# A change to a kernel

A Trainium2 kernel in raw Bass. Each change is traced through the code before it is run; then its result is given, and at the end why.

## The inputs

From the reference program:

~~~python
kernel_name = 'mk_gnn_preln_d1_gnn_r8_7d2c9c'
~~~

The reference program's inputs, by name, type and shape:

~~~text
x: float32 [6250, 128]
src: int32 [100000]
dst: int32 [100000]
edge_type_8: int32 [100000]
node_type_8: int32 [6250]
L0_gnn_Wk: float32 [2, 8, 128, 128]
L0_gnn_Wq: float32 [2, 8, 128, 128]
L0_gnn_Wv: float32 [2, 8, 128, 128]
L0_gnn_Wa: float32 [2, 8, 128, 128]
L0_gnn_pri: float32 [2, 8, 8]
L0_gnn_Watt: float32 [2, 8, 8, 16, 16]
L0_gnn_Wmsg: float32 [2, 8, 8, 16, 16]
L0_gnn_skip: float32 [2, 8]
L0_gnn_ln_g: float32 [2, 128]
L0_gnn_ln_b: float32 [2, 128]
L0_gnn_Wff: float32 [128, 128]
L0_gnn_bff: float32 [128]
~~~

## The kernel

This version passes the check below. Parts that the changes do not touch are left out, as marked.

~~~python
import concourse.bass as bass
from concourse import mybir
from contextlib import ExitStack
F32 = mybir.dt.float32
BF16 = mybir.dt.bfloat16
I32 = mybir.dt.int32
ALU = mybir.AluOpType
ACT = mybir.ActivationFunctionType
AX = mybir.AxisListType
P = 128
N = 6250
E = 100000
D = 128
H = 8
HS = D // H
TN = 8
R = 8
L = 2
NT = 50
NP = NT * P
G = 14
GH = G * H
B = 56
U = 4
T = B * G
EP = T * P
Q = 112
K7 = T // Q
W = K7 * P
NB = 16
BIG = 1e30
# ... lines 32 to 42 left out
def constants(nc, sb, sem):
    c = {}
    c["ident"] = sb("ident", [P, P])
    c["row"] = sb("row_iota", [P, P])
    c["before"] = sb("before", [P, P])
    c["ones"] = sb("ones", [P, P])
    c["tile_mask"] = sb("tile_mask", [GH, G])
    c["head_of_row"] = sb("head_of_row", [GH, H])
# ... lines 51 to 56 stand in the diff
        def _(pool):
# ... lines 58 to 64 stand in the diff
            g.affine_select(out=c["before"][:, :], in_=one[:, :], compare_op=ALU.is_ge, fill=0.0, base=-1,
                            pattern=[[1, P]], channel_multiplier=-1).then_inc(made, 1)
            g.affine_select(out=c["head_of_feature"][:, :], in_=one[0:H, :], compare_op=ALU.is_ge, fill=0.0,
# ... lines 68 to 81 stand in the diff
                                    c["ident"][0:GH, 0:GH].rearrange("p (g h) -> p h g", h=H),
                                    axis=AX.X, op=ALU.add).then_inc(copied, 1)
    return c
def edge_lists(nc, sem, dst, src, etype, edge_dst, edge_key, unsorted):
    full = E // W
    rest = E - full * W
    loaded, filled, keyed, stored, counted, summed = (sem(f"lists_{x}") for x in (
        "loaded", "filled", "keyed", "stored", "counted", "summed"))
    with ExitStack() as st:
        sb = lambda n, s, d=F32: st.enter_context(nc.sbuf_tensor(n, s, d))
# ... lines 92 to 94 left out
        ps = st.enter_context(nc.psum_tensor("l_ps", [1, 1], F32))
# ... lines 96 to 131 left out
def edge_sort(nc, c, sem, edge_dst, edge_key, unsorted, slots):
    s = Signals(sem, "sort")
    C1, C2 = 10, 6
    with ExitStack() as st:
        sb = lambda n, sh, d=F32: st.enter_context(nc.sbuf_tensor(f"s_{n}", sh, d))
        dst, key = sb("dst", [P, T], I32), sb("key", [P, T], I32)
        dstf, number = sb("dstf", [P, T]), sb("number", [P, T])
        after, diag, same = sb("after", [P, P]), sb("diag", [P, P]), sb("same", [P, P])
        zero, count, run = sb("zero", [P, NT]), sb("count", [P, NT]), sb("run", [P, NT])
        col, rank, total, held, place = (sb(n, [P, 1]) for n in ("col", "rank", "total", "held", "place"))
        idx, key_c, to, to1 = (sb(n, [P, 1], I32) for n in ("idx", "key_c", "to", "to1"))
        ps = st.enter_context(nc.psum_tensor("s_ps", [P, P], F32))
# ... lines 144 to 150 left out
        with nc.Block() as block:
# ... lines 152 to 168 left out
                    def then(ins, wait=True):
                        k[0] += 1
                        ins.then_inc(s["dv"], 1)
                        if wait:
                            dve.wait_ge(s["dv"], at + k[0])
# ... lines 174 to 178 left out
                    then(v.tensor_tensor(after[:, :], after[:, :], c["ident"][:, :], ALU.subtract))
# ... lines 180 to 186 left out
                        then(v.tensor_scalar(diag[:, :], c["ident"][:, :], col[:, 0:1], None, ALU.mult))
# ... lines 188 to 220 left out
                    nc.tensor.matmul(ps1[:, :], c["before"][:, :], run[:, NT - 1:NT], start=True, stop=True).then_inc(s["pe"], 1)
            @block.gpsimd
            def _(pool):
                g = nc.gpsimd
                at = lambda ap: bass.IndirectOffsetOnAxis(ap=ap[:, 0:1], axis=0)
                def ready():
                    pool.sem_inc(s["go"], 1)
                with where_unsorted(pool):
# ... lines 229 to 241 left out
                    with pool.Fori(0, T) as t:
# ... lines 243 to 247 left out
                        g.indirect_dma_start(out=edge_dst.rearrange("(e o) -> e o", o=1), out_offset=at(to1), in_=idx[:, :],
                                             in_offset=None).then_inc(s["put"], 16)
                        g.indirect_dma_start(out=edge_key.rearrange("(e o) -> e o", o=1), out_offset=at(to), in_=key_c[:, :],
                                             in_offset=None).then_inc(s["put"], 16)
                        pool.wait_ge(s["put"], (t * 2 + T + 2) * 16)
                        ready()
                    pool.wait_ge(s["put"], 16 * 3 * T)
                    ready()
def edge_tables(nc, c, sem, x, ntype, edge_dst, edge_key, tab, scratch):
    s = Signals(sem, "tables")
    with ExitStack() as st:
        sb = lambda n, sh, d=F32: st.enter_context(nc.sbuf_tensor(n, sh, d))
        cur, prev, key, lo_i, hi_i = (sb(f"e_{n}", [Q, W], I32) for n in ("cur", "prev", "key", "lo_i", "hi_i"))
        start, cid, rank, keyf, lo, hi = (sb(f"e_{n}", [Q, W]) for n in ("start", "cid", "rank", "keyf", "lo", "hi"))
        base, w0 = sb("e_base", [Q, 1]), sb("e_w0", [Q, K7])
        w0_i = sb("e_w0_i", [Q, K7], I32)
# ... lines 264 to 273 stand in the diff
        xr = sb("e_xr", [P, NT, XW])
        ps_t = [st.enter_context(nc.psum_tensor(f"e_ps_t{u}", [P, K7 + 1, P], F32)) for u in range(2)]
        ps_h = st.enter_context(nc.psum_tensor("e_ps_h", [P, NT], F32))
        ps_s = st.enter_context(nc.psum_tensor("e_ps_s", [P, 256], F32))
# ... lines 278 to 284 stand in the diff
                sp.dma_start(cur[:, :], edge_dst[1:EP + 1].rearrange("(p w) -> p w", w=W)).then_inc(s["loaded"], 16)
                sp.dma_start(prev[:, :], edge_dst[0:EP].rearrange("(p w) -> p w", w=W)).then_inc(s["loaded"], 16)
                sp.dma_start(key[:, :], edge_key.rearrange("(p w) -> p w", w=W)).then_inc(s["loaded"], 16)
# ... lines 288 to 294 left out
                w0_d = scratch["w0"].rearrange("(b s) -> b s", s=NB)
                with nc.allow_non_contiguous_dma(reason="a few words, once"):
                    sp.dma_start(w0_d[:, 0:K7], w0_i[0:Q:2, :]).then_inc(s["stored"], 16)
                    sp.dma_start(w0_d[:, K7:G], w0_i[1:Q:2, :]).then_inc(s["stored"], 16)
                    sp.dma_start(w0_d[:, G:NB], w0_i[0:Q:2, 0:NB - G]).then_inc(s["stored"], 16)
# ... lines 300 to 306 stand in the diff
                rank_d = scratch["rank"].rearrange("(b g o e) -> g o b e", g=G, e=P, o=1)
                for g in range(G):
                    sp.dma_start(lrb[g * H:(g + 1) * H, :, :], rank_d[g].to_broadcast([H, B, P])).then_inc(s["lrb_in"], 16)
                sp.wait_ge(s["rows_in"], 48)
            @block.vector
            def _(dve):
                v = nc.vector
                n = [0]
                def did(ins):
                    ins.then_inc(s["dv"], 1)
                    n[0] += 1
                def then(ins):
                    did(ins)
                    dve.wait_ge(s["dv"], n[0])
# ... lines 321 to 326 left out
                did(v.tensor_copy(hi[:, :], hi_i[:, :]))
                then(v.tensor_tensor_scan(cid[:, :], start[:, :], start[:, :], 0.0, ALU.add, ALU.max))
                dve.wait_ge(s["pe"], 1)
                then(v.tensor_scalar(cid[:, :], cid[:, :], ps_s[0:Q, 0:1], -1.0, ALU.add, ALU.add))
                c3 = cid[:, :].rearrange("p (k e) -> p k e", e=P)
                r3 = rank[:, :].rearrange("p (k e) -> p k e", e=P)
                s3 = start[:, :].rearrange("p (k e) -> p k e", e=P)
# ... lines 334 to 350 stand in the diff
                    v.tensor_tensor(hot_lo[u][:, :, :], row_b[:, :].rearrange("p (o e) -> p o e", o=1).to_broadcast([P, G, P]),
                                    lo_t[:, bass.ds(b * G, G)].rearrange("p (g o) -> p g o", o=1).to_broadcast([P, G, P]),
                                    ALU.is_equal).then_inc(s["hot"], 1)
                hots(0, 0, None)
                hots(1, 1, None)
                with dve.Fori(1, HALF) as i:
                    hots(i * 2, 0, i)
                    hots(i * 2 + 1, 1, i)
                dve.wait_ge(s["counted"], B + 1)
# ... lines 360 to 406 left out
            def _(act):
                def hots(b, u, i):
# ... lines 409 to 414 left out
                    nc.scalar.activation(hot_hi[u][:, :, :], off, ACT.Relu, bias=c["ones"][:, 0:1], scale=-1.0).then_inc(s["hot_hi"], 1)
                hots(0, 0, None)
                hots(1, 1, None)
                with act.Fori(1, HALF) as i:
# ... lines 419 to 421 left out
            def _(pool):
                g = nc.gpsimd
                g.memset(xr[:, :, :], 0.0).then_inc(s["filled"], 1)
# ... lines 425 to 430 stand in the diff
                        pool.wait_ge(s["hot_hi"], b - 1)
                    g.tensor_tensor(off_hi[u][:, :, :], row_b[:, 0:NT].rearrange("p (o e) -> p o e", o=1).to_broadcast([P, G, NT]),
                                    hi_t[:, bass.ds(b * G, G)].rearrange("p (g o) -> p g o", o=1).to_broadcast([P, G, NT]),
# ... lines 434 to 444 left out
def node_stage(nc, c, s, put_out, spent, l, tab, scratch, acc, weights, out):
    q_out, h_out = ([s[f"{x}_out{u}"] for u in range(2)] if l < L else None for x in "qh")
    first, last = l == 0, l == L
    PAIRS = NT // 2
    P2 = 2 * P
    HALF_R = R * 2 * HS
# ... lines 451 to 454 left out
    with ExitStack() as st:
        sb = lambda n, sh, d=F32: st.enter_context(nc.sbuf_tensor(f"n{l}_{n}", sh, d))
        pb = lambda n, sh: st.enter_context(nc.psum_tensor(f"n{l}_{n}", sh, F32))
# ... lines 458 to 474 left out
        ids = [sb(f"ids{u}", [P, 1], I32) for u in range(2)]
        ps_turn = pb("ps_turn", [P, 2, 256])
        if not last:
# ... lines 478 to 484 left out
            ps_kv, ps_q, ps_rel = pb("ps_kv", [P, 2, P2]), pb("ps_q", [P, 2, 256]), pb("ps_rel", [P, 4, 2, HALF_R])
# ... lines 486 to 490 left out
        def over(engine, step):
            start, stop = 1, PAIRS - 4
            for p in range(-LIN, start):
                step(p, p % 2, p // 2)
            with engine.Fori(0, (stop - start) // 2) as i:
                for n in range(2):
                    step(i * 2 + (start + n), (start + n) % 2, i + (start + n) // 2)
            for p in range(stop, PAIRS):
                step(p, p % 2, p // 2)
        def real(p):
            return not isinstance(p, int) or 0 <= p < PAIRS
        def early(p, n):
            return isinstance(p, int) and p < n
        def pair(a, p):
            return a[:, bass.ds(p * 2, 2), :]
# ... lines 506 to 514 left out
        with nc.Block() as block:
# ... lines 516 to 519 left out
                def did(ins):
                    ins.then_inc(s["dv"], 1)
                    n[0] += 1
                def then(ins):
                    did(ins)
                    dve.wait_ge(s["dv"], n[0])
# ... lines 526 to 572 left out
                    def then(ins, wait=True):
                        k[0] += 1
                        ins.then_inc(s["norm"], 1)
                        if wait:
                            dve.wait_ge(s["norm"], p * NORM + k[0])
# ... lines 578 to 660 left out
                    load(xr[:, :, :], tiles(scratch["rows"]), s["rows"])
# ... lines 662 to 728 left out
                def turned(p, u):
                    act.wait_ge(s["turn"], p + 1)
                    if not early(p, 2):
                        act.wait_ge(s["y_ps"], p * 2 - 2)
                    a.activation(ht[u][:, :, :], ps_turn[:, 0, :].rearrange("p (t n) -> p t n", t=2), ACT.Copy).then_inc(s["ht"], 1)
# ... lines 734 to 756 left out
            def _(pe):
# ... lines 758 to 771 left out
                def turn(p, u):
                    pe.wait_ge(s["norm"], (p + 1) * NORM)
                    if not early(p, 1):
                        pe.wait_ge(s["ht"], p)
                    for j in range(2):
                        ins = t_.transpose(ps_turn[:, 0, j * P:(j + 1) * P], final[u][:, j, :],
                                           c["ident"][:, :])
                    ins.then_inc(s["turn"], 1)
# ... lines 780 to 795 left out
                def related(p, j):
# ... lines 797 to 802 left out
                    for a in range(2):
                        for q in range(4):
                            rows = slice(q * 32, (q + 1) * 32)
                            ins = t_.matmul(ps_rel[:, q, a, :], kv_t[rows, a, j * P:(j + 1) * P],
# ... lines 807 to 839 left out
            def _(pool):
# ... lines 841 to 843 left out
                def put(i, u, peeled=False):
# ... lines 845 to 852 left out
                    pool.sem_inc(s["go"], 1)
                    if last:
                        g.indirect_dma_start(out=out[:, :], out_offset=bass.IndirectOffsetOnAxis(ap=ids[u][:, :], axis=0),
                                             in_=y[u][:, :], in_offset=None, bounds_check=N - 1, oob_is_err=False).then_inc(put_out[u], 16)
                    else:
                        g.indirect_dma_start(out=scratch["kv"].rearrange("(n r) d -> n (r d)", r=R),
                                             out_offset=bass.IndirectOffsetOnAxis(ap=ids[u][:, :], axis=0),
                                             in_=kv[u][:, :, :, :].rearrange("p r a d -> p (r a d)"), in_offset=None).then_inc(put_out[u], 16)
                put(0, 0, True)
                put(0, 1, True)
                with pool.Fori(1, NT // 2) as i:
                    for u in range(2):
                        put(i, u)
                for u in range(2):
# ... lines 867 to 885 stand in the diff
        carry = [sb(f"carry{u}", [H, G + 1]) for u in range(2)]
        into, top1, delta, grown = (sb(n, [H, G]) for n in ("into", "top1", "delta", "grown"))
# ... lines 888 to 894 stand in the diff
        for_dve, for_act = pb("ps_dve", [P, 512]), pb("ps_act", [P, 512])
        score_t, ends_ps, into_ps = for_dve[0:GH, 0:P], for_dve[0:H, 128:128 + 2 * G], for_dve[0:GH, 160:161]
        exp_ps, scale_ps = for_act[:, 0:GH], for_act[:, 128:128 + G]
        def over(engine, body, after, count=B):
            for j in range(U):
                body(0, j, j)
            with engine.Fori(1, count // U) as i:
                for j in range(U):
                    body(i, j, i * U + j)
            if after:
                after()
        def in_flight(i, j, b):
            whole = isinstance(b, int)
            return tuple(None if whole and not 0 <= b - n < B else (b - n, (j - n) % U) for n in range(3))
        def early(b, n):
            return isinstance(b, int) and b < n
        def windows(engine, regs, b, g):
# ... lines 912 to 922 stand in the diff
                        sp.wait_ge(s["spread"], (b - 1) * NF)
# ... lines 924 to 976 stand in the diff
                                 axis=AX.X).then_inc(s["score"], 1)
                def own_maxima(b):
                    dve.wait_ge(s["score_t"], b + 1)
                    dve.wait_ge(s["seam"], b + 1)
                    v.tensor_tensor_scan(fwd[:, :], seam[:, 0:P], score_t, -BIG, ALU.add, ALU.max).then_inc(s["chain"], 1)
                    dve.wait_ge(s["chain"], b * CHAIN + 1)
                    v.tensor_tensor_scan(top[:, ::-1], seam[:, 1:P + 1][:, ::-1], fwd[:, ::-1], -BIG, ALU.add, ALU.max).then_inc(s["chain"], 1)
                    dve.wait_ge(s["chain"], b * CHAIN + 2)
                    v.tensor_tensor(ends[:, :, :], c["tile_mask"][:, :].rearrange("p (o g) -> p o g", o=1).to_broadcast([GH, 2, G]),
# ... lines 986 to 993 stand in the diff
                    v.tensor_tensor_scan(ca[:, 1:G + 1], tab["pass"][:, bass.ds(b * G, G)], ends_ps[:, G:2 * G],
                                         cb[:, G:G + 1], ALU.add, ALU.max).then_inc(s["chain"], 1)
                    dve.wait_ge(s["chain"], b * CHAIN + 4)
                    v.tensor_tensor(into[:, :], ca[:, 0:G], tab["new"][:, bass.ds(b * G, G)], ALU.add).then_inc(s["chain"], 1)
                    dve.wait_ge(s["chain"], b * CHAIN + 5)
                    v.tensor_tensor(top1[:, :], into[:, :], ends_ps[:, 0:G], ALU.max).then_inc(s["chain"], 1)
                    v.tensor_tensor(into_x[:, :, :], into[:, :].rearrange("p (g o) -> p g o", o=1).to_broadcast([H, G, H]),
                                    c["ident"][0:H, 0:H].rearrange("p (o h) -> p o h", o=1).to_broadcast([H, G, H]),
                                    ALU.mult).then_inc(s["carry"], 1)
                    dve.wait_ge(s["chain"], b * CHAIN + 6)
                    v.tensor_tensor(delta[:, :], into[:, :], top1[:, :], ALU.subtract).then_inc(s["scale"], 1)
                def shift(b):
                    dve.wait_ge(s["carry_ps"], b + 1)
                    v.tensor_tensor_scan(m[:, :], seam[:, 0:P], top[:, :], into_ps, ALU.add, ALU.max).then_inc(s["chain"], 1)
                    dve.wait_ge(s["chain"], b * CHAIN + 7)
# ... lines 1009 to 1043 stand in the diff
                over(dve, step, end, B - U)
                dve.wait_ge(s["column"], T)
            @block.scalar
# ... lines 1047 to 1071 stand in the diff
                    a.activation(seam[:, :], tab["seam"][:, bass.ds(b, 1), :].rearrange("p o e -> p (o e)"),
# ... lines 1073 to 1104 stand in the diff
                over(act, step, end)
# ... lines 1106 to 1177 stand in the diff
                over(pe, step, end)
CHAIN = 7
def gnn(nc: bass.Bass, x, src, dst, edge_type_8, node_type_8, Wk, Wq, Wv, Wa, pri, Watt, Wmsg, skip, ln_g, ln_b,
        Wff, bff, out):
    weights = dict(Wk=Wk, Wq=Wq, Wv=Wv, Wa=Wa, pri=pri, Watt=Watt, Wmsg=Wmsg, skip=skip, ln_g=ln_g, ln_b=ln_b,
# ... lines 1183 to 1196 stand in the diff
        tab["pass"] = sb("tile_pass_sb", [H, T], BF16)
        unsorted = sb("unsorted", [1, 1], I32)
        edge_lists(nc, sem, dst, src, edge_type_8, edge_dst, edge_key, unsorted)
        edge_sort(nc, c, sem, edge_dst, edge_key, unsorted, dram("dst_slots", [NP, 1]))
        edge_tables(nc, c, sem, x, node_type_8, edge_dst, edge_key, tab, scratch)
        acc = sb("acc", [P, 2, NP])
# ... lines 1203 to 1224 left out
~~~

## The check

Each version is built for the chip and then run in the instruction-level simulator with its race detector on. The run must end, and the outputs must be finite and agree with the reference within bounds. A version can fail by a data race, a semaphore race, a deadlock, NaN or inf, wrong values, a read of memory that it has not written, or a refusal by the build. The simulator fills memory that was never written with NaN and refuses most reads of bytes that still belong to an earlier tile.

## Change 1, to the kernel above

~~~diff
--- before.py
+++ after.py
@@ -51,6 +51,7 @@
     c["head_of_feature"] = sb("head_of_feature", [H, D])
     c["type_iota"] = sb("type_iota", [P, TN])
     c["type_iota_i"] = sb("type_iota_i", [P, P], I32)
+    c["number_i"], c["number"] = sb("number_i", [P, 1], I32), sb("number", [P, 1])
     made, copied = sem("constants_made"), sem("constants_copied")
     with nc.Block() as block:
         @block.gpsimd
@@ -58,7 +59,8 @@
             g = nc.gpsimd
             g.memset(c["ones"][:, :], 1.0).then_inc(made, 1)
             g.iota(c["type_iota_i"][:, :], [[1, P]], base=0, channel_multiplier=0).then_inc(made, 1)
-            pool.wait_ge(made, 2)
+            g.iota(c["number_i"][:, :], [[0, 1]], base=0, channel_multiplier=1).then_inc(made, 1)
+            pool.wait_ge(made, 3)
             one = c["ones"]
             g.affine_select(out=c["ident"][:, :], in_=one[:, :], compare_op=ALU.is_equal, fill=0.0, base=0,
                             pattern=[[1, P]], channel_multiplier=-1).then_inc(made, 1)
@@ -68,14 +70,15 @@
                             base=0, pattern=[[1, D]], channel_multiplier=-HS).then_inc(made, 1)
             g.affine_select(out=c["tile_mask"][:, :], in_=one[0:GH, 0:G], compare_op=ALU.is_ge, fill=0.0,
                             base=0, pattern=[[-H, G]], channel_multiplier=1).then_inc(made, 1)
-            pool.wait_ge(made, 6)
+            pool.wait_ge(made, 7)
             g.affine_select(out=c["head_of_feature"][:, :], in_=c["head_of_feature"][:, :], compare_op=ALU.is_ge,
                             fill=0.0, base=HS - 1, pattern=[[-1, D]], channel_multiplier=HS).then_inc(made, 1)
             g.affine_select(out=c["tile_mask"][:, :], in_=c["tile_mask"][:, :], compare_op=ALU.is_ge,
                             fill=0.0, base=H - 1, pattern=[[H, G]], channel_multiplier=-1).then_inc(made, 1)
         @block.vector
         def _(dve):
-            dve.wait_ge(made, 8)
+            dve.wait_ge(made, 9)
+            nc.vector.tensor_copy(c["number"][:, :], c["number_i"][:, :]).then_inc(copied, 1)
             nc.vector.tensor_copy(c["row"][:, :], c["type_iota_i"][:, :]).then_inc(copied, 1)
             nc.vector.tensor_copy(c["type_iota"][:, :], c["type_iota_i"][:, 0:TN]).then_inc(copied, 1)
             nc.vector.tensor_reduce(c["head_of_row"][:, :],
@@ -264,10 +267,12 @@
         new_f, pas_f = sb("e_new", [Q, K7], BF16), sb("e_pas", [Q, K7], BF16)
         lo_t, hi_t = sb("e_lo_t", [P, T], BF16), sb("e_hi_t", [P, T], BF16)
         row_b = sb("e_row_b", [P, P], BF16)
+        rank_b = sb("e_rank_b", [Q, W], BF16)
         hot_lo = [sb(f"e_hot_lo{u}", [P, G, P], BF16) for u in range(2)]
         hot_hi = [sb(f"e_hot_hi{u}", [P, G, NT], BF16) for u in range(2)]
         off_hi = [sb(f"e_off_hi{u}", [P, G, NT], BF16) for u in range(2)]
         zero_b = sb("e_zero_b", [P, P], BF16)
+        zero_rank = sb("e_zero_rank", [P, G], BF16)
         has, pre, tot, run, num, cf = (sb(f"e_{n}", [P, NT]) for n in ("has", "pre", "tot", "run", "num", "cf"))
         nt_i, n_i, compact = sb("e_nt_i", [P, NT], I32), sb("e_n_i", [P, NT], I32), sb("e_compact", [P, NT], I32)
         lrb = sb("e_lrb", [GH, B, P])
@@ -278,7 +283,7 @@
         full = N // P
         rest = N - full * P
         HALF = B // 2
-        tiles_of = lambda a: a[:, :].rearrange("p (q k) -> p k q", k=K7)
+        tiles_of = lambda a: a.rearrange("p (q k) -> p k q", k=K7)
         with nc.Block() as block:
             @block.sync
             def _(sp):
@@ -300,7 +305,11 @@
                 sp.dma_start(scratch["rank"].rearrange("(p w) -> p w", w=W), rank[:, :]).then_inc(s["stored"], 16)
                 sp.dma_start(scratch["new"].rearrange("(p w) -> p w", w=K7), new_f[:, :]).then_inc(s["stored"], 16)
                 sp.dma_start(scratch["pas"].rearrange("(p w) -> p w", w=K7), pas_f[:, :]).then_inc(s["stored"], 16)
-                sp.wait_ge(s["stored"], 96)
+                sp.wait_ge(s["rank16"], 1)
+                sp.wait_ge(s["pads"], 2)
+                sp.dma_start(scratch["rank16"][0:EP].rearrange("(p w) -> p w", w=W), rank_b[:, :]).then_inc(s["stored"], 16)
+                sp.dma_start(scratch["rank16"][EP:EP + G * P].rearrange("(p w) -> p w", w=G), zero_rank[:, :]).then_inc(s["stored"], 16)
+                sp.wait_ge(s["stored"], 128)
                 sp.dma_start(tab["w0"][:, :], scratch["w0"].rearrange("(p w) -> p w", p=1)).then_inc(s["rows_in"], 16)
                 for to, of in ((tab["new"], scratch["new"]), (tab["pass"], scratch["pas"])):
                     sp.dma_start(to[:, :], of.rearrange("(p w) -> p w", p=1).to_broadcast([H, T])).then_inc(s["rows_in"], 16)
@@ -334,17 +343,18 @@
                 did(v.tensor_copy(w0_i[:, :], c3[:, :, 0]))
                 then(v.tensor_tensor(r3, c3, c3[:, :, 0:1].to_broadcast([Q, K7, P]), ALU.subtract))
                 then(v.tensor_scalar(new_f[:, :], s3[:, :, 0], -BIG, None, ALU.mult))
+                v.tensor_copy(rank_b[:, :], rank[:, :]).then_inc(s["rank16"], 1)
                 did(v.scalar_tensor_tensor(out=pas_f[:, :], in0=r3[:, :, P - 1], scalar=-BIG, in1=new_f[:, :],
                                            op0=ALU.mult, op1=ALU.add))
                 then(v.tensor_copy(row_b[:, :], c["row"][:, :]))
                 dve.wait_ge(s["pe"], 2)
-                did(v.tensor_copy(tiles_of(tab["rank"]), ps_t[0][:, 0:K7, 0:Q]))
+                did(v.tensor_copy(tiles_of(tab["rank"][:, :]), ps_t[0][:, 0:K7, 0:Q]))
                 dve.wait_ge(s["pe"], 3)
-                did(v.tensor_copy(tiles_of(tab["key"]), ps_t[1][:, 0:K7, 0:Q]))
+                did(v.tensor_copy(tiles_of(tab["key"][:, 0:T]), ps_t[1][:, 0:K7, 0:Q]))
                 dve.wait_ge(s["pe"], 4)
-                did(v.tensor_copy(tiles_of(lo_t), ps_t[0][:, 0:K7, 0:Q]))
+                did(v.tensor_copy(tiles_of(lo_t[:, :]), ps_t[0][:, 0:K7, 0:Q]))
                 dve.wait_ge(s["pe"], 5)
-                then(v.tensor_copy(tiles_of(hi_t), ps_t[1][:, 0:K7, 0:Q]))
+                then(v.tensor_copy(tiles_of(hi_t[:, :]), ps_t[1][:, 0:K7, 0:Q]))
                 def hots(b, u, i):
                     if i is not None:
                         dve.wait_ge(s["counted"], b - 1)
@@ -425,6 +435,8 @@
                 g.memset(nt_i[:, :], 0).then_inc(s["filled"], 1)
                 g.memset(zero_b[:, :], 0.0).then_inc(s["filled"], 1)
                 g.iota(n_i[:, :], [[P, NT]], base=0, channel_multiplier=1).then_inc(s["filled"], 1)
+                g.memset(zero_rank[:, :], 0.0).then_inc(s["pads"], 1)
+                g.memset(tab["key"][:, T:T + U * G], 0).then_inc(s["pads"], 1)
                 pool.wait_ge(s["dv"], 17)
                 def offsets(b, u, i):
                     if i is not None:
@@ -867,19 +879,22 @@
                     pool.wait_ge(put_out[u], 8 * NT)
 def edge_stage(nc, c, s, rows_in, spent, l, tab, scratch, acc):
     q_in = [s[f"q_in{u}"] for u in range(2)]
+    ranks_in = [s[f"ranks_in{u}"] for u in range(2)]
     TP = G // 2
     EARLY = 8
     FOUR = 4
     NF = -(-G // FOUR)
+    AHEAD = 2 * U
     fours = [range(FOUR * k, min(G, FOUR * (k + 1))) for k in range(NF)]
     with ExitStack() as st:
         sb = lambda n, sh, d=F32: st.enter_context(nc.sbuf_tensor(f"g{l}_{n}", sh, d))
         pb = lambda n, sh: st.enter_context(nc.psum_tensor(f"g{l}_{n}", sh, F32))
-        ids = [sb(f"ids{j}", [P, G], I32) for j in range(U)]
+        ids = [sb(f"ids{u}", [P, U * G], I32) for u in range(2)]
         rows = [sb(f"rows{j}", [P, G, 2 * D]) for j in range(U)]
         qw = [sb(f"qw{u}", [P, G, D]) for u in range(2)]
+        rank_row = [sb(f"rank_row{u}", [P, G * P], BF16) for u in range(2)]
+        hot_t = [sb(f"hot_t{u}", [P, G, P]) for u in range(2)]
         hot = [sb(f"hot{j}", [P, G, P]) for j in range(U)]
-        hot_t = sb("hot_t", [P, G, P])
         score = sb("score", [P, G, H])
         fwd, top, m, shifted, exp_t = (sb(n, [GH, P]) for n in ("fwd", "top", "m", "shifted", "exp_t"))
         ends = sb("ends", [GH, 2, G])
@@ -888,7 +903,6 @@
         into_x = sb("into_x", [H, G, H])
         seam = sb("seam", [GH, P + 1], BF16)
         scale = [sb(f"scale{u}", [P, G]) for u in range(2)]
-        firsts = [sb(f"firsts{u}", [P, G, 2]) for u in range(2)]
         ps_q = [pb(f"ps_q{u}", [P, FOUR, D]) for u in range(2)]
         ps_hot = [pb(f"ps_hot{u}", [P, FOUR, P]) for u in range(2)]
         ps_sum = [pb(f"ps_sum{u}", [P, 2, 2, P]) for u in range(2)]
@@ -912,11 +926,16 @@
             if g % 4 == 0:
                 engine.reg_load(regs, tab["w0"][0:1, bass.ds(b * NB + g, 4)])
             return engine.snap(regs[g % 4], min_val=0, max_val=N)
+        def pair(k):
+            return range(2 * k, 2 * k + 2)
         with nc.Block() as block:
             @block.sync
             def _(sp):
                 spent.clear(sp)
                 regs = [sp.alloc_register(f"sp_window{l}_{k}") for k in range(4)]
+                rank_d = scratch["rank16"].rearrange("(b o w) -> b o w", o=1, w=G * P)
+                def ranks(b, u):
+                    sp.dma_start(rank_row[u][:, :], rank_d[bass.ds(b, 1), :, :].rearrange("b o w -> (b o) w").to_broadcast([P, G * P])).then_inc(ranks_in[u], 16)
                 def batch(i, j, b):
                     u = j % 2
                     if not early(b, 2):
@@ -924,53 +943,64 @@
                     for g in range(G):
                         w = windows(sp, regs, b, g)
                         sp.dma_start(qw[u][:, g, :], scratch["q"][bass.ds(w, P), :]).then_inc(q_in[u], 16)
+                    if not early(b, 1):
+                        sp.wait_ge(s["hot_t"], b)
+                    ranks(b + 1, 1 - u)
+                ranks(0, 0)
                 over(sp, batch, None)
             @block.gpsimd
             def _(pool):
                 g_ = nc.gpsimd
-                def batch(i, j, b):
-                    if not early(b, U):
-                        pool.wait_ge(s["sums"], (b - U + 1) * TP)
-                    g_.tensor_copy(ids[j][:, :], tab["key"][:, bass.ds(b * G, G)]).then_inc(s["ids"], 1)
-                    pool.wait_ge(s["ids"], b + 1)
-                    pool.sem_inc(s["go"], 1)
+                def number(first, u):
+                    g_.tensor_copy(ids[u][:, :], tab["key"][:, bass.ds(first * G, U * G)]).then_inc(s["ids"], 1)
+                def batch(b, j, half, turn):
                     for g in range(G):
+                        if g % FOUR == 0 and not early(b, U):
+                            pool.wait_ge(s["sums"], (b - U) * TP + min(TP, g // 2 + 2))
+                        if g == EARLY and j == U - 1:
+                            number(b + 1, 1 - half)
+                        if g == 0 and j == 0:
+                            pool.wait_ge(s["ids"], turn + 1)
+                        if g == 0:
+                            pool.sem_inc(s["go"], 1)
                         g_.indirect_dma_start(out=rows[j][:, g, :], out_offset=None, in_=scratch["kv"][:, :],
-                                              in_offset=bass.IndirectOffsetOnAxis(ap=ids[j][:, g:g + 1], axis=0)).then_inc(rows_in[2 * j + (g >= EARLY)], 16)
-                    if isinstance(b, int) and b == 0:
-                        g_.memset(acc[:, :, :], 0.0).then_inc(s["zeroed"], 1)
-                        for u in range(2):
-                            g_.memset(carry[u][:, :], -BIG).then_inc(s["zeroed"], 1)
-                over(pool, batch, None)
+                                              in_offset=bass.IndirectOffsetOnAxis(ap=ids[half][:, j * G + g:j * G + g + 1], axis=0)).then_inc(rows_in[2 * j + (g >= EARLY)], 16)
+                def eight(first, turn):
+                    for n in range(AHEAD):
+                        batch(first + n, n % U, n // U, turn + n // U)
+                number(0, 0)
+                eight(0, 0)
+                with pool.Fori(1, B // AHEAD) as i:
+                    eight(i * AHEAD, i * 2)
             @block.vector
             def _(dve):
                 v = nc.vector
                 regs = [dve.alloc_register(f"dve_window{l}_{k}") for k in range(4)]
-                def one_hot(b, j):
-                    if not early(b, U):
-                        dve.wait_ge(s["sums"], (b - U + 1) * TP)
-                    v.tensor_tensor(hot[j][:, :, :], c["row"][:, :].rearrange("p (o e) -> p o e", o=1).to_broadcast([P, G, P]),
-                                    tab["rank"][:, bass.ds(b * G, G)].rearrange("p (g o) -> p g o", o=1).to_broadcast([P, G, P]),
-                                    ALU.is_equal).then_inc(s["hot"], 1)
-                def columns(b, j, some):
-                    dve.wait_ge(s["copied"], b * G + some[-1] + 1)
-                    for g in some:
+                def one_hot(b, u, turn):
+                    dve.wait_ge(ranks_in[u], turn * 16)
+                    if not early(b, 2):
+                        dve.wait_ge(s["spread"], (b - 1) * NF)
+                        dve.wait_ge(s["turned_ps"], (b - 1) * NF)
+                    v.tensor_scalar(hot_t[u][:, :, :].rearrange("p g e -> p (g e)"), rank_row[u][:, :], c["number"][:, 0:1], None,
+                                    ALU.is_equal).then_inc(s["hot_t"], 1)
+                def columns(b, j, k):
+                    dve.wait_ge(s["copied"], b * G + 2 * k + 2)
+                    for g in pair(k):
                         w = windows(dve, regs, b, g)
                         if not (early(b, 1) and g == 0):
                             dve.wait_ge(s["column"], b * G + g)
                         at = acc[:, :, bass.ds(w, 1)]
-                        v.scalar_tensor_tensor(out=at, in0=at, scalar=scale[j % 2][:, g:g + 1], in1=firsts[j % 2][:, g, :].rearrange("p (a o) -> p a o", o=1),
+                        v.scalar_tensor_tensor(out=at, in0=at, scalar=scale[j % 2][:, g:g + 1], in1=ps_sum[(j * TP + k) % 2][:, g % 2, :, 0:1],
                                                op0=ALU.mult, op1=ALU.add).then_inc(s["column"], 1)
-                def products(i, j, b, some):
-                    for k in some:
-                        four = fours[k]
-                        if k == 0:
-                            dve.wait_ge(rows_in[2 * j], (i + 1) * 16 * EARLY)
-                        if k * FOUR == EARLY:
-                            dve.wait_ge(rows_in[2 * j + 1], (i + 1) * 16 * (G - EARLY))
-                        part = rows[j][:, four[0]:four[-1] + 1, 0:D]
-                        dve.wait_ge(s["spread"], b * NF + k + 1)
-                        v.tensor_tensor(part, part, ps_q[k % 2][:, 0:len(four), :], ALU.mult).then_inc(s["prod"], 1)
+                def products(i, j, b, k):
+                    four = fours[k]
+                    if k == 0:
+                        dve.wait_ge(rows_in[2 * j], (i + 1) * 16 * EARLY)
+                    if k * FOUR == EARLY:
+                        dve.wait_ge(rows_in[2 * j + 1], (i + 1) * 16 * (G - EARLY))
+                    part = rows[j][:, four[0]:four[-1] + 1, 0:D]
+                    dve.wait_ge(s["spread"], b * NF + k + 1)
+                    v.tensor_tensor(part, part, ps_q[k % 2][:, 0:len(four), :], ALU.mult).then_inc(s["prod"], 1)
                 def scores(j, b):
                     dve.wait_ge(s["prod"], b * NF + NF)
                     v.reduce_sum(score[:, :, :], rows[j][:, :, 0:D].rearrange("p g (h d) -> p g h d", h=H),
@@ -986,8 +1016,6 @@
                                     top[:, 0:P:P - 1].rearrange("p (a o) -> p a o", o=1).to_broadcast([GH, 2, G]),
                                     ALU.mult).then_inc(s["ends"], 1)
                 def carried(b, j):
-                    if early(b, 1):
-                        dve.wait_ge(s["zeroed"], 3)
                     dve.wait_ge(s["ends_ps"], b + 1)
                     ca, cb = carry[j % 2], carry[1 - j % 2]
                     v.tensor_copy(ca[:, 0:1], cb[:, G:G + 1]).then_inc(s["chain"], 1)
@@ -1009,35 +1037,51 @@
                     v.tensor_tensor(shifted[:, :], score_t, m[:, :], ALU.subtract).then_inc(s["shifted"], 1)
                 def messages(b, j):
                     dve.wait_ge(s["exp_sb"], b + 1)
-                    v.tensor_tensor(rows[j][:, :, D:2 * D], rows[j][:, :, D:2 * D], rows[j][:, :, 0:D], ALU.mult).then_inc(s["message"], 1)
+                    part = rows[j][:, :, D:2 * D].rearrange("p g (h d) -> p g h d", h=H)
+                    v.tensor_tensor(part, part, exp_ps.rearrange("p (g h o) -> p g h o", h=H, o=1).to_broadcast([P, G, H, HS]),
+                                    ALU.mult).then_inc(s["message"], 1)
                 def step(i, j, b):
                     new, mid, old = in_flight(i, j, b)
                     if mid:
                         own_maxima(mid[0])
-                    if new:
-                        products(i, j, b, [0])
+                    if old:
+                        columns(*old, 0)
+                    if new:
+                        products(i, j, b, 0)
                     if mid:
                         carried(*mid)
+                    if old:
+                        columns(*old, 1)
                     if new and in_flight(i, j + 1, b + 1)[0]:
-                        one_hot(b + 1, (j + 1) % U)
+                        one_hot(b + 1, (j + 1) % 2, i * 2 + (j + 1) // 2 + 1)
                     if mid:
                         shift(mid[0])
-                    if new:
-                        products(i, j, b, [1])
-                    if old:
-                        columns(*old, range(0, 4))
-                    if new:
-                        products(i, j, b, [2])
-                    if old:
-                        columns(*old, range(4, 8))
-                    if new:
-                        products(i, j, b, [3])
+                    if old:
+                        columns(*old, 2)
+                    if new:
+                        products(i, j, b, 1)
+                    if old:
+                        columns(*old, 3)
+                    if new:
+                        products(i, j, b, 2)
+                    if old:
+                        columns(*old, 4)
+                    if new:
+                        products(i, j, b, 3)
+                    if old:
+                        columns(*old, 5)
+                    if new:
                         scores(j, b)
                     if mid:
                         messages(*mid)
                     if old:
-                        columns(*old, range(8, G))
-                one_hot(0, 0)
+                        columns(*old, 6)
+                v.memset(acc[:, 0, :], 0.0).then_inc(s["zeroed"], 1)
+                v.memset(acc[:, 1, :], 0.0).then_inc(s["zeroed"], 1)
+                for u in range(2):
+                    v.memset(carry[u][:, :], -BIG).then_inc(s["zeroed"], 1)
+                one_hot(0, 0, 1)
+                dve.wait_ge(s["zeroed"], 4)
                 def end():
                     for n in range(U + 2):
                         step(B // U - 1, n, B - U + n)
@@ -1047,25 +1091,21 @@
             def _(act):
                 a = nc.scalar
                 regs = [act.alloc_register(f"act_window{l}_{k}") for k in range(4)]
-                def copies(b, j, some):
-                    for g in some:
+                def copies(b, j, k):
+                    for g in pair(k):
                         w = windows(act, regs, b, g)
-                        ps = ps_sum[(j * TP + g // 2) % 2]
                         if g % 2 == 0:
-                            act.wait_ge(s["sums"], b * TP + g // 2 + 1)
-                            a.activation(firsts[j % 2][:, g:g + 2, :].rearrange("p g (a o) -> p g a o", o=1),
-                                         ps[:, :, :, 0:1], ACT.Copy)
+                            act.wait_ge(s["sums"], b * TP + k + 1)
                         if early(b, 1) and g == 0:
-                            act.wait_ge(s["zeroed"], 3)
+                            act.wait_ge(s["zeroed"], 4)
                         else:
                             act.wait_ge(s["copied"], b * G + g)
-                        a.activation(acc[:, :, bass.ds(w + 1, P - 1)], ps[:, g % 2, :, 1:P],
+                        a.activation(acc[:, :, bass.ds(w + 1, P - 1)], ps_sum[(j * TP + k) % 2][:, g % 2, :, 1:P],
                                      ACT.Copy).then_inc(s["copied"], 1)
-                def turned(b, some):
-                    for k in some:
-                        four = fours[k]
-                        act.wait_ge(s["turned_ps"], b * NF + k + 1)
-                        a.activation(hot_t[:, four[0]:four[-1] + 1, :], ps_hot[k % 2][:, 0:len(four), :], ACT.Copy).then_inc(s["turned"], 1)
+                def turned(b, j, k):
+                    four = fours[k]
+                    act.wait_ge(s["turned_ps"], b * NF + k + 1)
+                    a.activation(hot[j][:, four[0]:four[-1] + 1, :], ps_hot[k % 2][:, 0:len(four), :], ACT.Copy).then_inc(s["turned"], 1)
                 def flags(b):
                     if not early(b, 1):
                         act.wait_ge(s["chain"], b * CHAIN)
@@ -1073,32 +1113,41 @@
                                  ACT.Copy).then_inc(s["seam"], 1)
                 def step(i, j, b):
                     new, mid, old = in_flight(i, j, b)
-                    if new:
-                        turned(b, range(0, 3))
-                    if old:
-                        copies(*old, range(0, 4))
+                    if old:
+                        copies(*old, 0)
+                    if new:
+                        turned(b, j, 0)
+                    if old:
+                        copies(*old, 1)
                     if mid:
                         act.wait_ge(s["scale"], mid[0] + 1)
                         a.activation(grown[:, :], delta[:, :], ACT.Exp).then_inc(s["scale_sb"], 1)
-                    if new:
-                        turned(b, [3])
-                    if old:
-                        copies(*old, range(4, 8))
+                    if old:
+                        copies(*old, 2)
                     if mid:
                         act.wait_ge(s["scale_ps"], mid[0] + 1)
                         a.activation(scale[mid[1] % 2][:, :], scale_ps, ACT.Copy).then_inc(s["scale_sb"], 1)
                         act.wait_ge(s["shifted"], mid[0] + 1)
                         a.activation(exp_t[:, :], shifted[:, :], ACT.Exp).then_inc(s["exp_t"], 1)
-                    if old:
-                        copies(*old, range(8, 10))
+                    if new:
+                        turned(b, j, 1)
+                    if old:
+                        copies(*old, 3)
                     if mid:
                         act.wait_ge(s["exp_ps"], mid[0] + 1)
                         a.activation(rows[mid[1]][:, :, 0:D].rearrange("p g (h d) -> p g h d", h=H),
                                      exp_ps.rearrange("p (g h o) -> p g h o", h=H, o=1).to_broadcast([P, G, H, HS]), ACT.Copy).then_inc(s["exp_sb"], 1)
                     if old:
-                        copies(*old, range(10, G))
+                        copies(*old, 4)
+                    if new:
+                        turned(b, j, 2)
+                        turned(b, j, 3)
+                    if old:
+                        copies(*old, 5)
                     if new:
                         flags(b)
+                    if old:
+                        copies(*old, 6)
                 def end():
                     for n in range(2):
                         step(B // U, n, B + n)
@@ -1106,72 +1155,75 @@
             @block.tensor
             def _(pe):
                 t = nc.tensor
-                def sums(b, j, some):
-                    for g in some:
-                        if g == 0:
-                            pe.wait_ge(s["message"], b + 1)
-                        if g % 2 == 0 and not (early(b, 1) and g < 4):
-                            pe.wait_ge(s["copied"], b * G + g - 2)
-                        ps = ps_sum[(j * TP + g // 2) % 2]
+                def sums(b, j, k):
+                    if k == 0:
+                        pe.wait_ge(s["message"], b + 1)
+                        pe.wait_ge(s["turned"], (b + 1) * NF)
+                    if not (early(b, 1) and k < 2):
+                        pe.wait_ge(s["column"], b * G + 2 * k - 2)
+                    ps = ps_sum[(j * TP + k) % 2]
+                    for g in pair(k):
                         t.matmul(ps[:, g % 2, 0, :], rows[j][:, g, D:2 * D], hot[j][:, g, :], start=True, stop=True)
                         ins = t.matmul(ps[:, g % 2, 1, :], rows[j][:, g, 0:D], hot[j][:, g, :], start=True, stop=True)
-                        if g % 2:
-                            ins.then_inc(s["sums"], 1)
-                def turn(b, j, some):
-                    for k in some:
-                        if k == 0:
-                            pe.wait_ge(s["hot"], b + 1)
-                        if not (early(b, 1) and k < 2):
-                            pe.wait_ge(s["turned"], b * NF + k - 1)
-                        for n, g in enumerate(fours[k]):
-                            ins = t.transpose(ps_hot[k % 2][:, n, :], hot[j][:, g, :], c["ident"][:, :])
-                        ins.then_inc(s["turned_ps"], 1)
-                def spread(i, j, b, some):
-                    for k in some:
-                        if k == 0:
-                            pe.wait_ge(q_in[j % 2], (i * 2 + j // 2 + 1) * 16 * G)
-                        pe.wait_ge(s["turned"], b * NF + k + 1)
-                        if not (early(b, 1) and k < 2):
-                            pe.wait_ge(s["prod"], b * NF + k - 1)
-                        for n, g in enumerate(fours[k]):
-                            ins = t.matmul(ps_q[k % 2][:, n, :], hot_t[:, g, :], qw[j % 2][:, g, :], start=True, stop=True)
-                        ins.then_inc(s["spread"], 1)
+                    ins.then_inc(s["sums"], 1)
+                def turn(b, j, k):
+                    if not (early(b, 1) and k < 2):
+                        pe.wait_ge(s["turned"], b * NF + k - 1)
+                    for n, g in enumerate(fours[k]):
+                        ins = t.transpose(ps_hot[k % 2][:, n, :], hot_t[j % 2][:, g, :], c["ident"][:, :])
+                    ins.then_inc(s["turned_ps"], 1)
+                def spread(i, j, b, k):
+                    if k == 0:
+                        pe.wait_ge(q_in[j % 2], (i * 2 + j // 2 + 1) * 16 * G)
+                        pe.wait_ge(s["hot_t"], b + 1)
+                    if not (early(b, 1) and k < 2):
+                        pe.wait_ge(s["prod"], b * NF + k - 1)
+                    for n, g in enumerate(fours[k]):
+                        ins = t.matmul(ps_q[k % 2][:, n, :], hot_t[j % 2][:, g, :], qw[j % 2][:, g, :], start=True, stop=True)
+                    ins.then_inc(s["spread"], 1)
                 def step(i, j, b):
                     new, mid, old = in_flight(i, j, b)
-                    if new:
-                        turn(b, j, [0, 1])
                     if mid:
                         pe.wait_ge(s["score"], mid[0] + 1)
                         t.transpose(score_t, score[:, :, :].rearrange("p g h -> p (g h)"), c["ident"][:, :]).then_inc(s["score_t"], 1)
                     if new:
-                        spread(i, j, b, [0])
-                        turn(b, j, [2])
-                    if old:
-                        sums(*old, range(0, 4))
+                        spread(i, j, b, 0)
+                    if old:
+                        sums(*old, 0)
+                    if new:
+                        turn(b, j, 0)
                     if mid:
                         pe.wait_ge(s["ends"], mid[0] + 1)
                         t.matmul(ends_ps, c["head_of_row"][:, :], ends[:, :, :].rearrange("p a g -> p (a g)"), start=True, stop=True).then_inc(s["ends_ps"], 1)
-                    if new:
-                        turn(b, j, [3])
-                        spread(i, j, b, [1])
-                    if old:
-                        sums(*old, range(4, 8))
+                    if old:
+                        sums(*old, 1)
+                    if new:
+                        spread(i, j, b, 1)
                     if mid:
                         pe.wait_ge(s["carry"], mid[0] + 1)
                         t.matmul(into_ps, into_x[:, :, :].rearrange("p g h -> p (g h)"), c["ones"][0:H, 0:1], start=True, stop=True).then_inc(s["carry_ps"], 1)
                         pe.wait_ge(s["scale_sb"], mid[0] * 2 + 1)
                         t.matmul(scale_ps, c["head_of_feature"][:, :], grown[:, :], start=True, stop=True).then_inc(s["scale_ps"], 1)
-                    if new:
-                        spread(i, j, b, [2])
-                    if old:
-                        sums(*old, range(8, 10))
-                    if new:
-                        spread(i, j, b, [3])
+                    if old:
+                        sums(*old, 2)
+                    if new:
+                        turn(b, j, 1)
+                        spread(i, j, b, 2)
+                    if old:
+                        sums(*old, 3)
                     if mid:
                         pe.wait_ge(s["exp_t"], mid[0] + 1)
                         t.transpose(exp_ps, exp_t[:, :], c["ident"][0:GH, 0:GH]).then_inc(s["exp_ps"], 1)
-                    if old:
-                        sums(*old, range(10, G))
+                    if new:
+                        turn(b, j, 2)
+                        spread(i, j, b, 3)
+                    if old:
+                        sums(*old, 4)
+                    if new:
+                        turn(b, j, 3)
+                    if old:
+                        sums(*old, 5)
+                        sums(*old, 6)
                 def end():
                     for n in range(2):
                         step(B // U, n, B + n)
@@ -1183,14 +1235,14 @@
                    Wff=Wff, bff=bff)
     dram = lambda n, sh, d=F32: nc.dram_tensor(n, sh, d, kind="Internal").ap()
     edge_dst, edge_key = dram("edge_dst", [EP + 1], I32), dram("edge_key", [EP], I32)
-    scratch = dict(w0=dram("window_starts", [B * NB], I32), rank=dram("edge_rank", [EP]), new=dram("tile_new", [T], BF16),
+    scratch = dict(w0=dram("window_starts", [B * NB], I32), rank=dram("edge_rank", [EP]), rank16=dram("edge_rank16", [EP + G * P], BF16), new=dram("tile_new", [T], BF16),
                    pas=dram("tile_pass", [T], BF16), type=dram("node_type_row", [NP], BF16), rows=dram("node_rows", [NP, XW]), h=dram("node_h", [NP, D]),
                    q=dram("node_q", [NP, D]), kv=dram("node_kv", [NP * R, 2 * D]))
     with ExitStack() as st:
         sb = lambda n, s, d=F32: st.enter_context(nc.sbuf_tensor(n, s, d))
         sem = lambda n: st.enter_context(nc.semaphore(n))
         c = constants(nc, sb, sem)
-        tab = dict(key=sb("edge_key_sb", [P, T], I32), rank=sb("edge_rank_sb", [P, T]),
+        tab = dict(key=sb("edge_key_sb", [P, T + U * G], I32), rank=sb("edge_rank_sb", [P, T]),
                    seam=sb("seam_flags", [GH, B, P + 1], BF16),
                    w0=sb("window_starts_sb", [1, B * NB], I32), new=sb("tile_new_sb", [H, T], BF16),
                    id=sb("node_id", [P, NT], I32), type=sb("node_type", [P, NT, TN]))
~~~

### Trace

1. The hunks, in order.
 - Constants: new `number_i` and `number`, `made` waits 2→3, 6→7, 8→9, one more `copied` increment.
 - `edge_tables`: new `rank_b`, `zero_rank`, semaphores `rank16` and `pads`, two DMAs into `rank16`, `stored` 96→128, `tab["key"]` wider by U*G = 56.
 - `edge_stage` buffers: `ids` two of 56, two `rank_row`, two `hot_t`, `firsts` gone.
 - SP: `ranks` DMAs on `ranks_in[u]`.
 - Pool: loads paced by `sums` per four tiles, ids numbered four batches at a time.
 - Vector: transposed one-hot, `columns` from PSUM, `messages` from `exp_ps`, memsets of `acc` and `carry`.
 - ScalarE and TensorE: per-pair and per-four reordering.
 - `gnn`: DRAM `edge_rank16`, wider key.

2. Constants. Pool makes memset, iota, iota = 3, then four selects = 7, then two = 9. Vector waits 9 before reading `number_i`. All three waits match.

3. `rank_b`. It is copied after `then(...new_f...)`, and `rank` itself was written under an earlier `then`. The increment goes to `rank16`, so the `dv` count that Pool tests at 17 does not move. SP waits `rank16` 1 and `pads` 2. Eight stores give 8*16 = 128. Sizes: EP = 784*128 = 100352 = 112*896, and the pad is 128*14 = G*P. Ranks lie in 0..127, exact in bf16. Every word of `edge_rank16` is written before `edge_stage`.

4. Space in `edge_stage`, bytes per partition. Constants 3200, tables 29464, `unsorted` 4 and `acc` 51200 make 83868. The stage: ids 448, rows 57344, qw 14336, rank_row 7168, hot_t 14336, hot 28672, score 448, five [GH,P] 2560, ends 112, carry 120, four [H,G] 224, into_x 448, seam 258, scale 112, in all 126586. The total is 210454 against about 212,800 (about 208 KiB), leaving about 2,300; rounding of small tensors takes under 1 KiB. Allocations in the left-out part of `gnn` cannot be added. PSUM is 2+2+2+1+1 = 8 banks. The printed lines fit.

5. Is `ids` overwritten under a gather? At b = 7, g = 8, Pool waits `sums` >= 3*7+6 = 27, then `number(8, 0)` writes `ids[0]`, last used by batches 0..3. Pair 5 of batch 3 follows `message` 3, which follows both `rows_in` waits, so those gathers have landed. At b = 3 no wait applies, but `ids[1]` is unread. Turns wait `turn + 1`: the counts 1, 2, 3 match one number per turn. Last: `number(56, 0)` reads key 784..839, written under `pads`.

6. Are rows reloaded too early? At g = 0 the wait covers pairs 0–1 (tiles 0–3); g = 4 needs 4 pairs, g = 8 needs 6, g = 12 needs 7. Each group is covered.

7. `hot_t`. `one_hot(b+1)` waits `spread` and `turned_ps` at b*NF, so batch b-1 has been read by both TensorE uses. `turn` argument: b+1 = 4i+j+1 gives (b+1)//2+1 = 2i+(j+1)//2+1; for b = 5 (i=1, j=1) both are 4. `hot[j]` is rewritten after `turned_ps` of b, later in TensorE order than `sums(b-4)`, and matmuls complete in program order by the Trainium skill's TensorE page. No stale use.

8. PSUM banks. Does `columns` collide with ScalarE in `ps_sum`? It waits `copied` b*G+2k+2, after both copies of the pair. TensorE rewrites that bank after `column` b*G+2k-2, exactly the end of pair k-2. The parity carries on: j=3, k=6 gives 27, odd, and the next batch starts at 0. `messages` reads `exp_ps` after `exp_sb`; the next TensorE write of that bank needs `carry` of the next batch, later on Vector. `scalar_tensor_tensor` and `tensor_tensor` each take one PSUM input, which is legal.

9. A cycle? One middle step b: TensorE transposes the score, spreads 0, sums 0; ScalarE copies 0; Vector does columns 0, products 0. `turn(b,1)` needs `turned` 4b, from the last step; `spread 2` needs products 0, `sums 3` needs columns 1, `turn 2` needs `turned` 0, `spread 3` needs products 1, `sums 4` needs columns 2, `sums 6` needs columns 4. Each is issued earlier on its own queue without needing what waits for it. No cycle is found.

10. `ranks` in the loop. `ranks(b+1, 1-u)` follows `hot_t` >= b, so `one_hot(b-1)` has read that buffer and its semaphore wait has passed. First trips: `ranks(0,0)` and `ranks(1,1)` use separate buffers and semaphores.

11. `ranks` at the last trip. With b = 55, j = 3, u = 1, SP issues `ranks(56, 0)`: in bounds because of the pad, the 29th increment of `ranks_in[0]`, reaching 464. Who waits for it? `one_hot` runs for b = 0..55 only, since `in_flight(i, j + 1, b + 1)[0]` is None at 56. The last wait on `ranks_in[0]` is for b = 54: 28*16 = 448. SP ends with `over(sp, batch, None)`, and Vector's final wait is on `column`. No printed line waits for 464.

12. What follows? The stage's signals are handed on as `spent`, and a stage begins with `spent.clear(sp)`. The DMA page of the Trainium skill says a DMA's increment arrives when its data lands and that the completion semaphore is the ordering there is; an engine barrier does not wait for it. So the +16 on `ranks_in[0]` is unordered with the clear that follows, and the write to `rank_row[0]` is unordered with the next stage's use of those bytes. `node_stage` ends with `pool.wait_ge(put_out[u], 8 * NT)`, which points to stages collecting their own DMAs. The body of `clear` and the end of a block are not printed, so a generic drain there cannot be excluded.

13. Weighing. Counts, banks and queue order hold. The open place is the prefetch for batch 56, which no wait collects. The clear of its semaphore comes ahead of, or together with, reuse of the buffer, so a semaphore race is the likelier first report, with a data race on `rank_row[0]` second. In time the DMA would probably land well before, so only a detector that asks for ordering objects.

Verdict before the run: it fails with a semaphore race (chance of passing: 42 in 100).

### Result

The version failed with a data race.

~~~text
RaceCondition: Single-core race (core 0)
WRITE(n1_bd0) without proper synchronization with prior op WRITE(g0_rank_row0) that updates edges_ranks_in0 to 464, but this WRITE only waited on edges_ranks_in0 >= 448. The prior op is SDMA packets on HWDGE queue of SP (qSPDynamicHW) engines 0,1,2,3,4,5,6,7,8,9,10,11,12,13,14,15 (#962 on engine 0).
Prior Instruction I-3058 :  SP DMACopy out=[dt.bfloat16@g0_rank_row0_set:[[1792, 128], [1, 1792]], R64[SP_bcreg0_lo:SP_bcreg0_hi]] in=[dt.bfloat16@edge_rank16_set:R[SP_tmp_3056][[0, 128], [1, 1792]], R64[SP_bcreg0_lo:SP_bcreg0_hi]] queue=qSPDynamicHW mode=Copy oob_is_err=True cce_op=AluOpType.bypass single_packet=False ant_dge_precooked=True  update:S[edges_ranks_in0]+=16
Current Instruction I-8807 : DVE Memset out=[dt.float32@n1_bd0_set:[[256, 128], [1, 256]]] mode=Const constant=0  update:S[nodes_built]++1
~~~

## Trying a fix

Steps 11 and 12 found it: `g0_rank_row0`, 464 on `edges_ranks_in0` and the 448 waited for are `ranks(56, 0)`; `n1_bd0` reuses the bytes. SP must collect it, as `edge_tables` does `rows_in`. Pool's `number(56, 0)`, the 15th `ids` increment, has no wait either.

~~~diff
--- before.py
+++ after.py
@@ -949,4 +949,5 @@
                 ranks(0, 0)
                 over(sp, batch, None)
+                sp.wait_ge(ranks_in[0], (B // 2 + 1) * 16)
             @block.gpsimd
             def _(pool):
@@ -973,4 +974,5 @@
                 with pool.Fori(1, B // AHEAD) as i:
                     eight(i * AHEAD, i * 2)
+                pool.wait_ge(s["ids"], B // U + 1)
             @block.vector
             def _(dve):
~~~

SP issues one row load at the start and 28 after odd batches, so its new wait is for 29 * 16 = 464. Pool numbers once and then 14 times, so it waits for 15. Both counts are reached, and nothing in the stage waits on what follows them. The end of the block likely carries SP's wait to Vector's memset. The remaining risk is a fault further on, in node stage 1 or the next edge stage. Chance of passing: 85 in 100.

The patched version passed the check.

The run confirms that the patched version, not run on a chip, passes with both waits, and the patch cures the fault. "SP must collect it" is too strong: a wait for the full count on Vector could serve too. That the missing wait on `ids` is a fault is not proven.

## Why change 1 failed

A buffer that a stage has released may be written again only after the last DMA into it is known to have landed, and the message asks for that count. Before the change no load ran ahead of the last batch: SP filled only `qw`, and `spread` waited for every fill through `q_in`.

On a chip the hazard exists, since the Trainium skill's DMA page makes the full completion count the proof that data has landed. Whether the prefetch would ever land late was not run.

The trace in hindsight. The trace reached the cause in steps 11 and 12. The forecast failed in the ranking of step 13, which put the semaphore clear ahead of the reuse of the bytes without checking which the code supports better.

The clear in question was never located. `spent.clear(sp)` in `edge_stage` clears its `spent` argument, while `ranks_in` comes from `s`, so the printed clear is not shown to touch this semaphore in this stage. The buffer, by contrast, is plainly released: `sb` allocates through `st.enter_context`, and `node_stage` allocates its own tensors the same way. That made the data race the better supported first report.

Step 12 also credits the DMA page with saying that an engine barrier does not wait for a DMA. The page says that the completion semaphore is the ordering a kernel author has and that the full count shows landing; it does not speak of engine barriers. A late increment against a clear is not shown to be a fault here. If a later clear does touch this semaphore, the added wait in the patched version makes SP see the last increment before it leaves the block.

To carry over. When a loop prefetches ahead, count the fills against the waits on each buffer's semaphore. If the last fill has no wait, look first at who reuses its bytes after the stage frees them.
